# A change to a kernel

A Trainium2 kernel in raw Bass. Each change is traced through the code before it is run; then its result is given, and at the end why.

## The inputs

From the reference program:

~~~python
kernel_name = 'mk_xattn_ffn_d1_seqx_r8_f4d3d4'
~~~

The reference program's inputs, by name, type and shape:

~~~text
x: float32 [64, 64, 256]
ctx_512: float32 [64, 64, 64]
L0_xattn_Wq: float32 [2048, 256]
L0_xattn_w_kc_q: float32 [16, 128, 192]
L0_xattn_w_kc_kv: float32 [16, 128, 64]
L0_xattn_W_qr: float32 [16, 192, 64]
L0_xattn_W_kr: float32 [16, 64, 64]
L0_xattn_Wo: float32 [256, 2048]
L0_ffn_w1: float32 [1024, 256]
L0_ffn_w2: float32 [256, 1024]
~~~

## The kernel

This version passes the check below. Parts that the changes do not touch are left out, as marked.

~~~python
from contextlib import ExitStack
import numpy as np
import concourse.bass as bass
from concourse import mybir
F32 = mybir.dt.float32
F32R = mybir.dt.float32r
BF16 = mybir.dt.bfloat16
I32 = mybir.dt.int32
ALU = mybir.AluOpType
ACT = mybir.ActivationFunctionType
AX = mybir.AxisListType
P = 128
B, S, D = 64, 64, 256
L, DC = 64, 64
H, K = 16, 128
DCQ, R = 192, 64
F = 1024
HP = H // 2
KC = D // P
FC = F // P
NT = B * S // P
BB = 4
NB = B // BB
TB = BB * S
SLOTS = HP * 2
MAGIC = 1.5 * 2.0 ** 23
# ... lines 27 to 30 left out
NG = NT // GT
GR = 4
GB = 4
RSTD_STEPS = 4
PART = 8
# ... lines 36 to 42 stand in the diff
    with ExitStack() as ctx:
        place = [(nc.sbuf_base + 63) // 64 * 64]
# ... lines 45 to 51 left out
        xs = sb("xs", [P, NT, D], F32)
        ah = sb("ah", [P, KC, H * DC], F32R)
        al = sb("al", [P, KC, H * DC], F32R)
# ... lines 55 to 58 left out
        ones = sb("ones", [P, P], F32)
        w1q = sb("w1q", [P, KC, F], BF16)
        w2q = sb("w2q", [P, FC, D], BF16)
        st6 = sb("st6", [P, 4, 6], F32)
        mv = sb("mv", [P, NT, 2], F32)
        rstd = sb("rstd", [P, NT], F32)
        nmean = sb("nmean", [P, NT], F32)
        xsum = sb("xsum", [P, NT], F32)
        c1 = sb("c1", [P, NT], F32)
        nw = [sb(f"nw{i}", [P, NT], F32) for i in range(2)]
        mhalf = sb("mhalf", [P, 4], F32)
        fw = [sb(f"fw{i}", [P, 4], F32) for i in range(3)]
        gm, c2 = [sb(n, [P, NT], F32) for n in ("gm", "c2")]
        stat, amax, scl = [sb(n, [P, NB + 2, 4], F32) for n in ("stat", "amax", "scl")]
        wfactor = sb("wfactor", [P, 2], F32)
        level = sb("level", [P, 4], F32)
        warm = sb("warm", [P, NB + 4], F32)
        warm2 = sb("warm2", [P, NB + 4], F32)
# ... lines 77 to 79 left out
        wscale = sb("wscale", [P, 2], F32)
        base = place[0]
        at = [base]
        kvn = sb("kvn", [P, NT + 1, DC], F32, at)
        kvs = sb("kvs", [P, NT, DC], F32, at)
        kvt = sb("kvt", [P, KR, P], F32, at)
        xh = sb("xh", [P, 2, KC, TB], F32R, at)
        xl = sb("xl", [P, 2, KC, TB], F32R, at)
# ... lines 88 to 98 left out
        rb = sb("rb", [P, 2, 512], F32, at)
# ... lines 100 to 106 left out
        xqt = sb("xqt", [P, 2, KC, P], BF16, at)
# ... lines 108 to 120 left out
        kv_s = sb("kv_s", [P, NT, DC], F32, at)
        at_s = sb("at_s", [P, HP, D], F32, [late - 2 * 2 * 512 * 4])
        em_s = sb("em_s", [P, 2, P], F32, [ffn - 2 * D * 4 - KC * P * 4])
# ... lines 124 to 131 left out
        w1_s = sb("w1_s", [P, KC, F], F32, at)
        w2_s = sb("w2_s", [P, FC, D], F32, at)
# ... lines 134 to 139 left out
        rinv_d = nc.dram_tensor("rinv_d", [2, 2, 2, 512], F32, kind="Internal").ap()
        names = []
        names += """qr_k_loaded0 qr_k_loaded1 kr_loaded wq_loaded0 wq_loaded1 kv_loaded kv_rest_loaded turn_loaded ident_loaded em_loaded
            x_loaded0 x_loaded1 x_loaded2 x_loaded3 x_loaded4 x_loaded5 x_loaded6 x_loaded7 wkv_loaded w1_loaded w2_loaded wo_loaded kv_swapped shift_rows0 shift_rows1
# ... lines 144 to 150 stand in the diff
            g_scale_steps norm_steps g_scaled g_rounded products0 products1 outputs0 outputs1 kvt_turned kvt_copied""".split()
        sem = {n: ctx.enter_context(nc.semaphore(n)) for n in names}
        def at_least(e, s, value):
            if value > 0:
                e.wait_ge(s, value)
        def statistics(dve, first, last):
            for t in range(first, last + 1):
                if t < last:
                    if t >= 4:
                        dve.wait_ge(sem["bn_means"], t - 3)
                    if t % 4 == 0:
                        dve.wait_ge(sem[f"x_loaded{t // 4}"], 16)
                    dve.bn_stats(st6[:, t % 4, :], xs[:, t, :]).then_inc(sem["bn_stats"], 1)
                if t > first:
                    dve.wait_ge(sem["bn_stats"], t)
                    dve.bn_aggr(mv[:, t - 1, :], st6[:, (t - 1) % 4, :]).then_inc(sem["bn_means"], 1)
        def reciprocal_deviations(pool, part):
            c = slice(4 * part, 4 * part + 4)
            n = part * RSTD_STEPS
            pool.wait_ge(sem["bn_means"], 4 * part + 4)
            pool.tensor_scalar(nw[0][:, c], mv[:, c, 1], EPS_LN, 1.0, ALU.add, ALU.mult).then_inc(sem["rstd_steps"], 1)
            pool.tensor_scalar(nw[1][:, c], mv[:, c, 0], -1.0, 0.0, ALU.mult, ALU.add).then_inc(sem["rstd_steps"], 1)
            pool.wait_ge(sem["rstd_steps"], n + 1)
            pool.tensor_tensor(rstd[:, c], nw[0][:, c], mhalf[:, :], ALU.pow).then_inc(sem["rstd_steps"], 1)
            pool.wait_ge(sem["rstd_steps"], n + 3)
            pool.tensor_tensor(nmean[:, c], nw[1][:, c], rstd[:, c], ALU.mult).then_inc(sem["rstd_steps"], 1)
        hd = DC // 2
        def rope(e, part, done):
# ... lines 179 to 181 left out
            def wide(t):
                return t.unsqueeze(1).to_broadcast([P, PART, t.shape[-1]])
            e.tensor_tensor(kvn[:, c, :], kv_s[:, c, :], wide(turn[:, 0:DC]), ALU.mult).then_inc(done, 1)
            e.tensor_tensor(r[:, :, 0:hd], kv_s[:, c, hd:DC], wide(turn[:, DC:DC + hd]), ALU.mult).then_inc(done, 1)
            e.tensor_tensor(r[:, :, hd:DC], kv_s[:, c, 0:hd], wide(turn[:, DC + hd:2 * DC]), ALU.mult).then_inc(done, 1)
            e.wait_ge(done, n + 3)
            return e.tensor_tensor(kvn[:, c, :], kvn[:, c, :], r, ALU.add)
# ... lines 189 to 192 left out
        def tile(t):
            return 0 <= t < NT
        def turns(n):
            return range(4 * ((n + 2) // 4), 4 * ((n + 2) // 4) + 4) if n % 4 == 2 and n + 2 < NT else ()
# ... lines 197 to 235 left out
        def last_factors(queue, hh):
            hs, rows = slice(hh * HP, hh * HP + HP), slice(R * hh, R * hh + R)
            queue.dma_start(wk_b[rows, :, :], wk_t[P:DCQ, hs, :]).then_inc(sem[f"qr_k_loaded{hh}"], 16)
            queue.dma_start(wqr_b[rows, :, :], wqr[P:DCQ, hs, :]).then_inc(sem[f"qr_k_loaded{hh}"], 16)
        def norm_x(pool, t):
            at_least(pool, sem["xt_made"], t // 2)
            if t % 4 == 0:
                pool.wait_ge(sem["rstd_steps"], (t // 4 + 1) * RSTD_STEPS)
            pool.tensor_scalar(xn[:, t % 2, :], xs[:, t, :], rstd[:, t:t + 1], nmean[:, t:t + 1], ALU.mult, ALU.add).then_inc(sem["x_normed"], 1)
# ... lines 245 to 248 left out
        def x_t(pe, k):
            pe.wait_ge(sem["x_normed"], 2 * k + 2)
            free_bank(pe, "x", k)
            for c in range(KC):
# ... lines 253 to 259 left out
        with nc.Block() as block:
            @block.sync
            def _(sp):
                def shift_rows(u):
                    p = u % 2
                    sp.wait_ge(sem["row_maxima"], u + 1)
                    at_least(sp, sem["shifted"], 2 * (u - 1))
                    for gg in range(2):
                        sp.dma_start(shift[BB * gg:BB * gg + 2, p, :].bitcast(F32).rearrange("b (k s) -> b k s", s=32),
                                     nmax[:, p, 32 * gg:32 * gg + 32].bitcast(F32)).then_inc(sem[f"shift_rows{p}"], 16)
# ... lines 270 to 286 stand in the diff
                    sp.dma_start_transpose(xqt[:, t % 2, :, :], xq[:, t % 2, :]).then_inc(sem[f"xqt_turned{t % 2}"], 16)
                def turn_g(t):
                    sp.wait_ge(sem["g_rounded"], t + 1)
                    at_least(sp, sem[f"products{t % 2}"], t // 2)
                    sp.dma_start_transpose(qt[:, t % 2, :, :], qb[:, t % 2, :]).then_inc(sem[f"gqt_turned{t % 2}"], 16)
                def store(t):
                    sp.wait_ge(sem[f"outputs{t % 2}"], t // 2 + 1)
                    sp.dma_start(out[:, t, :], yo[:, t % 2, :]).then_inc(sem[f"out_stored{t % 2}"], 16)
                def factors(hh):
                    hs = slice(hh * HP, hh * HP + HP)
                    sp.dma_start(wqr_a[:, hs, :], wqr[0:P, hs, :]).then_inc(sem[f"qr_k_loaded{hh}"], 16)
                    sp.dma_start(wk_a[:, hs, :], wk_t[0:P, hs, :]).then_inc(sem[f"qr_k_loaded{hh}"], 16)
                def query_weights(hh):
                    hs = slice(hh * HP, hh * HP + HP)
                    sp.dma_start(wq_s[:, hs, :], wq[:, hs, :]).then_inc(sem[f"wq_loaded{hh}"], 16)
                def load_x(part):
                    c = slice(4 * part, 4 * part + 4)
                    sp.dma_start(xs[:, c, :], x[:, c, :]).then_inc(sem[f"x_loaded{part}"], 16)
                def swap_kv(part):
                    c = slice(PART * part, PART * part + PART)
                    sp.dma_start(kvs[0:DC, c, :], kvn[DC:P, c, :]).then_inc(sem["kv_swapped"], 16)
                    sp.dma_start(kvs[DC:P, c, :], kvn[0:DC, c, :]).then_inc(sem["kv_swapped"], 16)
                factors(0)
                sp.dma_start(turn[:, :], consts[:, 0:2 * DC]).then_inc(sem["turn_loaded"], 16)
                sp.dma_start(kv_s[:, 0:PART, :], kv[:, 0:PART, :]).then_inc(sem["kv_loaded"], 16)
                sp.dma_start(ident[:, :], consts[:, 2 * DC + 2 * BB * P:]).then_inc(sem["ident_loaded"], 16)
                last_factors(sp, 1)
                factors(1)
                load_x(0)
                query_weights(0)
                query_weights(1)
                sp.dma_start(em_s[:, :, :].rearrange("p b c -> p (b c)"), consts[:, 2 * DC:2 * DC + 2 * P]).then_inc(sem["em_loaded"], 16)
# ... lines 319 to 348 stand in the diff
                sp.wait_ge(sem["out_stored1"], 16 * (NT // 2))
            @block.gpsimd
            def _(pool):
                def ctx_lo(u, b):
                    pool.wait_ge(sem["ctx_hi"], 2 * u + b + 1)
# ... lines 354 to 356 left out
                def centre(t):
                    pool.wait_ge(sem["residuals"], t + 1)
                    if t == 0:
                        pool.wait_ge(sem["rope_done"], 3)
                    at_least(pool, sem["x_squared"], t - YR + 1)
                    at_least(pool, sem["x_maxima"], t - YR + 1)
                    at_least(pool, sem["x_scaled"], t - YR + 1)
                    pool.tensor_scalar(yc[:, t % YR, :], xs[:, t, :], -float(D), xsum[:, t:t + 1], ALU.mult, ALU.add).then_inc(sem["x_centred"], 1)
                def x_round(t):
                    pool.wait_ge(sem["x_scale_steps"], 2 * (t // 2 + 1))
                    at_least(pool, sem["x_rounded"], t)
                    pool.tensor_scalar(xa[:, :], yc[:, t % YR, :], c1[:, t:t + 1], MAGIC, ALU.mult, ALU.add).then_inc(sem["x_scaled"], 1)
                    pool.wait_ge(sem["x_scaled"], t + 1)
                    at_least(pool, sem[f"xqt_turned{t % 2}"], 16 * (t // 2))
                    pool.tensor_scalar(xq[:, t % 2, :], xa[:, :], 1.0, -MAGIC, ALU.mult, ALU.add).then_inc(sem["x_rounded"], 1)
                def g_round(t):
                    pool.wait_ge(sem["g_scale_steps"], 2 * (t + 1))
                    at_least(pool, sem["g_rounded"], t)
                    pool.tensor_scalar(tq[:, :], g[:, t % GB, :], c2[:, t:t + 1], MAGIC, ALU.mult, ALU.add).then_inc(sem["g_scaled"], 1)
                    pool.wait_ge(sem["g_scaled"], t + 1)
                    at_least(pool, sem[f"gqt_turned{t % 2}"], 16 * (t // 2))
                    pool.tensor_scalar(qb[:, t % 2, :], tq[:, :], 1.0, -MAGIC, ALU.mult, ALU.add).then_inc(sem["g_rounded"], 1)
                def norms(j):
                    halves = [(h, floor) for h, floor in ((0, LEAST1), (1, LEAST2)) if (j < NB, j >= 1)[h]]
                    c = slice(2 * halves[0][0], 2 * halves[-1][0] + 2)
                    v, r, t = fw[0], fw[1], fw[2]
                    done, n = sem["norm_steps"], norm_count(j) - 2 * len(halves) - 2
                    if j < NB:
                        pool.wait_ge(sem["x_squared"], 2 * j + 2)
                        pool.wait_ge(sem["x_maxima"], 2 * j + 2)
                        pool.wait_ge(sem["w_mean_steps"], 4)
                    if j >= 1:
                        pool.wait_ge(sem["g_squared"], 2 * j)
                        pool.wait_ge(sem["g_maxima"], 2 * j)
                        pool.wait_ge(sem["w_mean_steps"], 8)
                    at_least(pool, done, n)
                    for h, floor in halves:
                        pool.tensor_scalar(v[:, 2 * h:2 * h + 2], stat[:, j, 2 * h:2 * h + 2], floor, 1.0, ALU.max, ALU.mult).then_inc(done, 1)
                    n += len(halves)
                    pool.wait_ge(done, n)
                    pool.tensor_tensor(r[:, c], v[:, c], mhalf[:, c], ALU.pow).then_inc(done, 1)
                    pool.wait_ge(done, n + 1)
                    pool.tensor_tensor(t[:, c], r[:, c], amax[:, j, c], ALU.mult).then_inc(done, 1)
# ... lines 400 to 421 stand in the diff
                pool.memset(level[:, 0:2], -1.0 / 127.0).then_inc(sem["eps_set"], 1)
                pool.memset(level[:, 2:4], 1.0 / 127.0).then_inc(sem["eps_set"], 1)
# ... lines 424 to 426 left out
                reciprocal_deviations(pool, 0)
                for t in range(4):
                    norm_x(pool, t)
                reciprocal_deviations(pool, 1)
# ... lines 431 to 433 left out
                norm_x(pool, 4)
                norm_x(pool, 5)
                for n in range(LAST):
                    if n in (0, 1):
                        pool.wait_ge(sem["end_made"], 1)
# ... lines 439 to 461 stand in the diff
            @block.scalar
            def _(act):
                def q_out(k, b):
                    act.wait_ge(sem["queries"], 4 * k + b + 1)
                    at_least(act, sem["scores"], 2 * (k - 1))
                    act.activation(qf[:, k % 2, 2 * b:2 * b + 2, :], turn_bank("q", k, b).rearrange("p (h t) -> p h t", t=TB), ACT.Copy).then_inc(sem["q_copied"], 1)
# ... lines 468 to 471 left out
                def exp(u, b):
                    act.wait_ge(sem["shifted"], 2 * u + b + 1)
                    at_least(act, sem["contexts"], u - 1)
                    at_least(act, sem["quad_sums"], 2 * u + b - 3)
                    act.activation(pe32[:, u % 2, b, :], SB[b], ACT.Exp).then_inc(sem["exp_done"], 1)
                def ctx_hi(u, b):
                    act.wait_ge(sem["ctx_divided"], 2 * u + b + 1)
                    at_least(act, sem["projected"], u - 1)
                    act.activation(ch[:, u % 2, :, b * S:(b + 1) * S], cr[:, :, b * S:(b + 1) * S], ACT.Copy).then_inc(sem["ctx_hi"], 1)
# ... lines 481 to 487 stand in the diff
                    if half == 0:
                        act.wait_ge(sem["norm_steps"], norm_count(t // 2))
                        at_least(act, sem["g_scaled"], t - GB + 1)
                        at_least(act, sem["g_maxima"], t - GB + 1)
                        at_least(act, sem["g_squared"], t - GB + 1)
                    act.activation(g[:, t % GB, 512 * half:512 * half + 512], turn_bank("h", t, half), ACT.Gelu, scale=hscale(scl, t)).then_inc(sem["gelu_done"], 1)
# ... lines 494 to 500 stand in the diff
                    if part == 0:
                        act.wait_ge(sem[("w1_loaded", "w2_loaded")[k]], 16)
                    at_least(act, sem["w_abs_sums"], 4 * k + part)
                    act.activation(wabs_s[:, :], w, ACT.Abs, accum_out=wabs[:, k, part:part + 1]).then_inc(sem["w_abs_sums"], 1)
                def b_hi(q):
                    act.wait_ge(sem["b_made"], q + 1)
                    act.activation(bh[:, 2 * q:2 * q + 2, :], FOLD[q].rearrange("p (h d) -> p h d", d=D), ACT.Copy).then_inc(sem["b_hi_done"], 1)
# ... lines 508 to 529 left out
                act.activation(warm[:, NB + 3:NB + 4], ones[:, 0:1], ACT.Exp)
# ... lines 531 to 541 left out
                q_out(0, 0)
                a_hi(2)
                a_hi(3)
                q_out(0, 1)
                x_hi(act, 1)
                w_sum(0, 0)
                q_out(0, 2)
                w_sum(0, 1)
                q_out(0, 3)
                w_sum(0, 2)
                w_sum(0, 3)
                for n in range(LAST):
# ... lines 554 to 585 stand in the diff
                    if turns(n):
                        kvt_out((n + 2) // 4)
# ... lines 588 to 594 left out
                    if n % 2 == 0 and tile(n - 4):
                        act.activation(warm2[:, n // 2:n // 2 + 1], ones[:, 0:1], ACT.Gelu)
            @block.tensor
            def _(pe):
                def kv_t(m):
                    free_bank(pe, "k", m)
                    at_least(pe, sem["rope_done"], min((4 * m + 4) // PART, 3))
                    for i in range(4):
                        ins = pe.transpose(turn_bank("k", m)[:, i * P:(i + 1) * P], kvn[:, 4 * m + i:4 * m + i + 2, :].rearrange("p j d -> p (j d)"), ident[:, :])
                    ins.then_inc(sem["kvt_turned"], 1)
                def queries(k, b):
# ... lines 606 to 610 left out
                    for j in range(2):
                        o = turn_bank("q", k, b)[:, j * TB:(j + 1) * TB]
                        cols = slice((2 * b + j) * P, (2 * b + j + 1) * P)
                        for c in range(KC):
                            pe.matmul(o, ah[:, c, cols], xh[:, k % 2, c, :], start=(c == 0), stop=False)
                            pe.matmul(o, ah[:, c, cols], xl[:, k % 2, c, :], start=False, stop=False)
                            m = pe.matmul(o, al[:, c, cols], xh[:, k % 2, c, :], start=False, stop=(c == KC - 1))
# ... lines 618 to 632 left out
                def turned(u):
                    if u < NT:
# ... lines 635 to 642 left out
                    if u in (1, 3):
                        pe.wait_ge(sem["w_mean_steps"], 2 * u - 1)
                    pe.transpose(T[:, 0:P], red[:, u % 2, :], ident[:, :]).then_inc(sem["red_turned"], 1)
                def w_total(k):
                    pe.wait_ge(sem["w_abs_sums"], 4 * k + 4)
                    pe.wait_ge(sem["row_maxima"], 2 * k + 1)
                    at_least(pe, sem["rinv_steps"], 4 * k - 1)
                    pe.matmul(T[:, 2 * P + 4 * k:2 * P + 4 * k + 4], ones[:, :], wabs[:, k, :], start=True, stop=True).then_inc(sem["w_totals"], 1)
                def shifts(u):
                    pe.wait_ge(sem[f"shift_rows{u % 2}"], 32 * (u // 2 + 1))
                    if u == 0:
                        pe.wait_ge(sem["em_set"], 1)
                    for b in range(2):
                        pe.matmul(SB[b], em[:, b, :], shift[:, u % 2, :], start=False, stop=True, skip_group_check=True).then_inc(sem["shifted"], 1)
                def contexts(u):
                    pe.wait_ge(sem["exp_done"], 2 * u + 2)
                    if u % PART == 0:
                        pe.wait_ge(sem["kv_swapped"], 32 * (u // PART + 1))
                    at_least(pe, sem["ctx_divided"], 2 * u)
                    for b in range(2):
                        for gg in range(2):
                            src, dst = slice(64 * (gg ^ b), 64 * (gg ^ b) + 64), slice(64 * gg, 64 * gg + 64)
                            m = pe.matmul(CB[b][dst, :], (kvn, kvs)[gg][src, u, :], pe32[src, u % 2, b, :], start=True, stop=True, skip_group_check=True)
                    m.then_inc(sem["contexts"], 1)
# ... lines 667 to 673 stand in the diff
                        pe.matmul(O[:, 0:D], c_h, bh[:, hp, :], start=(hp == 0), stop=False)
                        pe.matmul(O[:, 0:D], c_h, bl[:, hp, :], start=False, stop=False)
                        m = pe.matmul(O[:, 0:D], c_l, bh[:, hp, :], start=False, stop=(hp == HP - 1))
                    if half == 1:
                        m.then_inc(sem["projected"], 1)
                def fold_out(q):
                    if q == 3:
                        pe.wait_ge(sem["b_lo_done"], 3)
# ... lines 682 to 685 left out
                                          skip_group_check=True)
                    m.then_inc(sem["b_made"], 1)
# ... lines 688 to 707 stand in the diff
                    m.then_inc(sem[f"products{t % 2}"], 1)
                def idle(out, times):
                    for i in range(times):
                        pe.matmul(out[:, 0:P], ones[:, :], ones[:, :], start=True, stop=True)
                def first_fold(hh):
                    pe.wait_ge(sem[f"qr_k_loaded{hh}"], 64)
                    for j in range(4):
                        for first in (True, False):
                            for e in range(2):
                                i, h = 2 * j + e, 8 * hh + 2 * j + e
                                rows = slice(R * hh, R * hh + R)
                                w, v = (wqr_a[:, h, :], wk_a[:, h, :]) if first else (wqr_b[rows, i, :], wk_b[rows, i, :])
# ... lines 720 to 722 left out
                def second_fold(hh):
# ... lines 724 to 726 left out
                    for j in range(4):
                        for e in range(2):
                            half, o = slice(R * e, R * e + R), 256 * hh + j * DC
                            m = pe.matmul(DB[e][:, o:o + DC], t_s[half, 4 * hh + j, :], wkr_s[half, 8 * hh + 2 * j + e, :],
# ... lines 731 to 752 left out
                def end_t():
                    free_bank(pe, "e")
                    pe.wait_ge(sem["const_set"], 2)
                    pe.transpose(turn_bank("e")[:, 0:P], kvn[:, NT - 1:NT + 1, :].rearrange("p j d -> p (j d)"), ident[:, :]).then_inc(sem["end_made"], 1)
# ... lines 757 to 764 left out
                kv_t(0)
# ... lines 766 to 781 left out
                for n in range(LAST):
# ... lines 783 to 787 left out
                    if n % 2 and tile(n - 5):
                        up(n - 5, 0)
# ... lines 790 to 830 stand in the diff
                        fold_out(0)
                        fold_out(1)
# ... lines 833 to 835 left out
            def _(dve):
# ... lines 837 to 843 left out
                def quadrant_sum(u, b):
# ... lines 845 to 847 left out
                    dve.tensor_reduce(red[:, (u + 1) % 2, 64 + 16 * b:80 + 16 * b], pe32[:, u % 2, b, :].rearrange("p (k s) -> p k s", s=32),
                                      AX.X, ALU.add, apply_transpose=True).then_inc(sem["quad_sums"], 1)
# ... lines 850 to 854 left out
                def row_sum(u):
                    hi = slice(64, 96)
                    dve.wait_ge(sem["red_turned"], u + 2)
                    dve.tensor_reduce(rs[hi, u % 2, :].rearrange("p (g s) -> p g s", s=32),
                                      T[hi, 0:P].rearrange("p (g a s) -> p g s a", g=2, a=2), AX.X, ALU.add).then_inc(sem["rinv_steps"], 1)
                    dve.wait_ge(sem["rinv_steps"], 2 * u + 1)
                    at_least(dve, sem[f"rinv_stored{u % 2}"], 32 * (u // 2))
                    dve.reciprocal(ri[hi, u % 2, :], rs[hi, u % 2, :]).then_inc(sem["rinv_steps"], 1)
# ... lines 863 to 869 stand in the diff
                def residual(t):
                    dve.wait_ge(sem["projected"], t + 1)
                    dve.scalar_tensor_tensor(out=xs[:, t, :], in0=O[:, 0:D], scalar=1.0, in1=xs[:, t, :], op0=ALU.mult, op1=ALU.add,
                                             accum_out=xsum[:, t:t + 1]).then_inc(sem["residuals"], 1)
                def x_max(t):
                    dve.wait_ge(sem["x_centred"], t + 1)
                    dve.tensor_reduce(hscale(amax, t), yc[:, t % YR, :], AX.X, ALU.max, apply_absolute_value=True).then_inc(sem["x_maxima"], 1)
                def x_scale(p):
                    c = slice(2 * p, 2 * p + 2)
                    dve.wait_ge(sem["x_maxima"], 2 * p + 2)
                    dve.scalar_tensor_tensor(out=gm[:, c], in0=amax[:, p, 0:2], scalar=FLOOR1, in1=level[:, 0:2], op0=ALU.max, op1=ALU.mult).then_inc(sem["x_scale_steps"], 1)
# ... lines 881 to 885 left out
                def g_scale(t):
                    c = slice(t, t + 1)
                    dve.wait_ge(sem["g_maxima"], t + 1)
                    dve.scalar_tensor_tensor(out=gm[:, c], in0=gscale(amax, t), scalar=FLOOR2, in1=level[:, 2:3], op0=ALU.max, op1=ALU.mult).then_inc(sem["g_scale_steps"], 1)
                    dve.wait_ge(sem["g_scale_steps"], 2 * t + 1)
                    dve.reciprocal(c2[:, c], gm[:, c]).then_inc(sem["g_scale_steps"], 1)
                def finish(t):
                    dve.wait_ge(sem[f"products{t % 2}"], t // 2 + 1)
                    dve.wait_ge(sem["norm_steps"], norm_count(t // 2 + 1))
                    at_least(dve, sem[f"out_stored{t % 2}"], 16 * (t // 2))
                    dve.scalar_tensor_tensor(out=yo[:, t % 2, :], in0=(O, T)[t % 2][:, D:2 * D], scalar=gscale(scl, t),
                                             in1=xs[:, t, :], op0=ALU.mult, op1=ALU.add).then_inc(sem[f"outputs{t % 2}"], 1)
                def w_means(k):
                    c = slice(k, k + 1)
                    dve.wait_ge(sem["w_totals"], k + 1)
                    dve.tensor_reduce(wtotal[:, c], T[:, 2 * P + 4 * k:2 * P + 4 * k + 4], AX.X, ALU.add).then_inc(sem["w_mean_steps"], 1)
                    dve.wait_ge(sem["w_mean_steps"], 4 * k + 1)
                    dve.tensor_scalar(wmean[:, c], wtotal[:, c], 1.0 / (F * D), EPS_Q, ALU.mult, ALU.max).then_inc(sem["w_mean_steps"], 1)
                    dve.tensor_scalar(wfactor[:, c], wtotal[:, c], 1.0 / (F * D * 127.0), EPS_Q / 127.0,
                                      ALU.mult, ALU.max).then_inc(sem["w_mean_steps"], 1)
                    dve.wait_ge(sem["w_mean_steps"], 4 * k + 2)
# ... lines 907 to 917 stand in the diff
                                      bh[:, 2 * q:2 * q + 2, :].bitcast(F32).rearrange("p h d -> p (h d)"), ALU.subtract).then_inc(sem["b_lo_done"], 1)
# ... lines 919 to 932 left out
                dve.tensor_copy(kvn[:, NT, :], kvn[:, 0, :]).then_inc(sem["first_turned"], 1)
                statistics(dve, 0, 4)
# ... lines 935 to 945 left out
                statistics(dve, 4, 6)
                a_lo(2)
                a_lo(3)
# ... lines 949 to 986 stand in the diff
                    if n == 0:
                        b_lo(0)
# ... lines 989 to 996 stand in the diff
    sin, cos = np.repeat(np.sin(a), 2, axis=-1), np.repeat(np.cos(a), 2, axis=-1)
# ... lines 998 to 1009 left out
def kernel(x, ctx_512, L0_xattn_Wq, L0_xattn_w_kc_q, L0_xattn_w_kc_kv, L0_xattn_W_qr, L0_xattn_W_kr, L0_xattn_Wo, L0_ffn_w1, L0_ffn_w2):
# ... lines 1011 to 1014 left out
    ins = {
        "x": lay(x, (NT, P, D), (1, 0, 2)),
# ... lines 1017 to 1029 left out
    aps["out"] = nc.dram_tensor("out", (P, NT, D), F32, kind="ExternalOutput").ap()
# ... lines 1031 to 1034 left out
~~~

## The check

Each version is built for the chip and then run in the instruction-level simulator with its race detector on. The run must end, and the outputs must be finite and agree with the reference within bounds. A version can fail by a data race, a semaphore race, a deadlock, NaN or inf, wrong values, a read of memory that it has not written, or a refusal by the build. The simulator fills memory that was never written with NaN and refuses most reads of bytes that still belong to an earlier tile.

## Change 1, to the kernel above

~~~diff
--- before.py
+++ after.py
@@ -36,7 +36,7 @@
 WARM = 16
 KR = 8
 YR = 4
-LAST = NT + 6
+LAST = NT + 5
 def norm_count(j):
     return sum(6 if 1 <= i < NB else 4 for i in range(j + 1))
 def build(nc, x, kv, wq, wk_t, wqr, wkr_t, wkv, wo_t, w1_t, w2_t, consts, out):
@@ -144,7 +144,7 @@
             rinv_stored0 rinv_stored1 rinv_spread xqt_turned0 xqt_turned1 gqt_turned0 gqt_turned1 out_stored0 out_stored1""".split()
         names += """const_set em_set eps_set t_made t_copied d_made d_act d_dve at_made at_act at_dve a_made a_hi a_lo_done first_steps first_turned
             rope_steps rope_done end_made end_copied bn_stats bn_means rstd_steps""".split()
-        names += """b_made b_hi_done b_lo_done w_abs_sums w_totals w_mean_steps w_rounded w2_rounded w_ternary""".split()
+        names += """b_made b_hi_done b_lo_done w_abs_sums w_totals w_mean_steps w_rounded w_ternary""".split()
         names += """x_normed xt_made xt_hi xt_lo queries q_copied scores quad_maxima red_turned row_maxima shifted exp_done
             quad_sums rinv_steps contexts ctx_divided ctx_hi ctx_lo projected residuals x_centred x_squared x_maxima""".split()
         names += """x_scale_steps x_scaled x_rounded hidden gelu_done g_squared g_maxima
@@ -270,17 +270,17 @@
                 def rinv_rows(u):
                     p = u % 2
                     sp.wait_ge(sem["rinv_steps"], 2 * u + 2)
-                    at_least(sp, sem["rinv_spread"], 32 * (u - 1))
+                    at_least(sp, sem["rinv_spread"], 16 * (u - 1))
                     for b in range(2):
-                        sp.dma_start(rinv_d[p, b, :, :].rearrange("g (k s) -> k g s", s=32),
+                        halves = rinv_d[p, :, b, :] if b == 0 else rinv_d[p, 1::-1, b, :]
+                        sp.dma_start(halves.rearrange("g (k s) -> k g s", s=32),
                                      ri[64 + 16 * b:64 + 16 * b + 16, p, :].rearrange("k (g s) -> k g s", s=32)).then_inc(sem[f"rinv_stored{p}"], 16)
                 def rinv_spread(u):
                     p = u % 2
                     sp.wait_ge(sem[f"rinv_stored{p}"], 32 * (u // 2 + 1))
                     at_least(sp, sem["ctx_divided"], 2 * u)
-                    for half in range(2):
-                        rows = rinv_d[p, :, :, :].rearrange("b g n -> (b g) n")[half:4 - half:3 - 2 * half, :]
-                        sp.dma_start(rb[64 * half:64 * half + 64, :, :], rows.partition_broadcast(64)).then_inc(sem["rinv_spread"], 16)
+                    rows = rinv_d[p, :, :, :].rearrange("h b n -> h (b n)").unsqueeze(1).to_broadcast([2, 64, 1024])
+                    sp.dma_start(rb[:, :, :].rearrange("(h q) b n -> h q (b n)", h=2), rows).then_inc(sem["rinv_spread"], 16)
                 def turn_x(t):
                     sp.wait_ge(sem["x_rounded"], t + 1)
                     at_least(sp, sem["hidden"], 2 * (t - 1))
@@ -319,30 +319,32 @@
                 load_x(1)
                 sp.wait_ge(sem["t_made"], 2)
                 sp.dma_start(w1_s[:, :, :], w1_t.rearrange("(a p) n -> p a n", p=P)).then_inc(sem["w1_loaded"], 16)
+                load_x(2)
                 sp.wait_ge(sem["first_turned"], 1)
                 swap_kv(0)
                 sp.dma_start(kv_s[:, PART:NT, :], kv[:, PART:NT, :]).then_inc(sem["kv_rest_loaded"], 16)
                 for n in range(LAST):
                     if n % 2 == 0 and tile(n - 5):
                         turn_g(n - 5)
-                    if n % 2 and tile(n - 7):
-                        store(n - 6)
-                        store(n - 7)
                     if tile(n):
                         shift_rows(n)
+                    if tile(n - 1):
+                        rinv_rows(n - 1)
+                    if n % 2 == 0 and tile(n - 4):
+                        turn_x(n - 4)
+                        turn_x(n - 3)
+                    if tile(n - 1):
+                        rinv_spread(n - 1)
                     if n == 0:
                         sp.dma_start(w2_s[:, :, :], w2_t.rearrange("(a p) n -> p a n", p=P)).then_inc(sem["w2_loaded"], 16)
-                    if 1 <= n < 7:
-                        load_x(n + 1)
+                    if 1 <= n < 6:
+                        load_x(n + 2)
                     if n in (3, 4, 5):
                         sp.wait_ge(sem["rope_done"], n - 2)
                         swap_kv(n - 2)
-                    if tile(n - 1):
-                        rinv_rows(n - 1)
-                        rinv_spread(n - 1)
-                    if n % 2 == 0 and tile(n - 4):
-                        turn_x(n - 4)
-                        turn_x(n - 3)
+                    if n % 2 == 0 and tile(n - 6):
+                        store(n - 6)
+                        store(n - 5)
                     if n % 2 and tile(n - 5):
                         turn_g(n - 5)
                 sp.wait_ge(sem["out_stored0"], 16 * (NT // 2))
@@ -400,22 +402,10 @@
                     pool.wait_ge(done, n + 2)
                     for h, floor in halves:
                         pool.tensor_scalar(scl[:, j, 2 * h:2 * h + 2], t[:, 2 * h:2 * h + 2], EPS_Q, wfactor[:, h:h + 1], ALU.max, ALU.mult).then_inc(done, 1)
-                def ternary_1():
-                    pool.wait_ge(sem["w_rounded"], 2)
-                    for c in range(KC):
-                        pool.tensor_scalar(w1q[:, c, :], w1_s[:, c, :], 1.0, -MAGIC, ALU.mult, ALU.add).then_inc(sem["w_ternary"], 1)
-                def ternary_2(step):
-                    for c in range(2):
-                        w = w2_s[:, 4 * c:4 * c + 4, :]
-                        if step == 0:
-                            pool.wait_ge(sem["w_mean_steps"], 8)
-                            pool.tensor_scalar(w, w, wscale[:, 1:2], 1.0, ALU.mult, ALU.min).then_inc(sem["w2_rounded"], 1)
-                        else:
-                            pool.wait_ge(sem["w2_rounded"], 2 * step - 1 + c)
-                        if step == 1:
-                            pool.tensor_scalar(w, w, -1.0, MAGIC, ALU.max, ALU.add).then_inc(sem["w2_rounded"], 1)
-                        if step == 2:
-                            pool.tensor_scalar(w2q[:, 4 * c:4 * c + 4, :], w, 1.0, -MAGIC, ALU.mult, ALU.add).then_inc(sem["w_ternary"], 1)
+                def ternary(k):
+                    pool.wait_ge(sem["w_rounded"], 2 * k + 2)
+                    w, q = ((w1_s, w1q), (w2_s, w2q))[k]
+                    pool.tensor_scalar(q[:, :, :], w[:, :, :], 1.0, -MAGIC, ALU.mult, ALU.add).then_inc(sem["w_ternary"], 1)
                 pool.memset(ones[:, :], 1.0).then_inc(sem["const_set"], 1)
                 pool.memset(mhalf[:, :], -0.5).then_inc(sem["eps_set"], 1)
                 pool.memset(kvn[:, NT - 1, :], 0.0).then_inc(sem["const_set"], 1)
@@ -439,23 +429,23 @@
                         rope(pool, n + 2, sem["rope_steps"]).then_inc(sem["rope_done"], 1)
                     if tile(n - 3):
                         centre(n - 3)
+                    if n % 2 == 0 and tile(n - 4):
+                        x_round(n - 4)
+                        x_round(n - 3)
+                    if n == 3 or n % 2 and 7 <= n < 17:
+                        reciprocal_deviations(pool, 2 if n == 3 else (n - 1) // 2)
+                    if n % 2 and tile(n + 5):
+                        norm_x(pool, n + 5)
+                        norm_x(pool, n + 6)
                     if tile(n - 2):
                         ctx_lo(n - 2, 0)
                         ctx_lo(n - 2, 1)
-                    if n % 2 == 0 and tile(n - 4):
-                        x_round(n - 4)
-                        x_round(n - 3)
                     if n % 2 == 0 and 0 <= (n - 4) // 2 <= NB:
                         norms((n - 4) // 2)
-                    if n % 2 and 3 <= n < 15:
-                        reciprocal_deviations(pool, (n + 1) // 2)
-                    if n % 2 and tile(n + 5):
-                        norm_x(pool, n + 5)
-                        norm_x(pool, n + 6)
                     if n == 2:
-                        ternary_1()
-                    if n in (2, 3, 5):
-                        ternary_2((0, 1, None, 2)[n - 2])
+                        ternary(0)
+                    if n == 5:
+                        ternary(1)
                     if n % 2 and tile(n - 5):
                         g_round(n - 5)
                         g_round(n - 4)
@@ -481,7 +471,7 @@
                 def square_x(t):
                     act.wait_ge(sem["x_centred"], t + 1)
                     at_least(act, sem["x_squared"], t)
-                    at_least(act, sem["g_squared"], t - 2 + t % 2)
+                    at_least(act, sem["g_squared"], t - 2)
                     act.activation(sqj[:, 0:D], yc[:, t % YR, :], ACT.Square, scale=float(D) ** -0.5, accum_out=hscale(stat, t)).then_inc(sem["x_squared"], 1)
                 def gelu(t, half):
                     act.wait_ge(sem["hidden"], 2 * t + half + 1)
@@ -494,7 +484,7 @@
                 def square_g(t):
                     act.wait_ge(sem["gelu_done"], 2 * t + 2)
                     at_least(act, sem["g_squared"], t)
-                    act.wait_ge(sem["x_squared"], min(t + 3 - t % 2, NT))
+                    act.wait_ge(sem["x_squared"], min(t + 3, NT))
                     act.activation(sqj[:, :], g[:, t % GB, :], ACT.Square, scale=float(F) ** -0.5, accum_out=gscale(stat, t)).then_inc(sem["g_squared"], 1)
                 def w_sum(k, part):
                     w = (w1_s[:, part // 2, 512 * (part % 2):512 * (part % 2) + 512], w2_s[:, 2 * part:2 * part + 2, :].rearrange("p a n -> p (a n)"))[k]
@@ -554,32 +544,33 @@
                     k, b = n // 2 + 1, 2 * (n % 2)
                     if n == 1:
                         b_hi(2)
+                    if tile(n - 3):
+                        square_x(n - 3)
                     if n % 2 and tile(n - 5):
-                        gelu(n - 5, 0)
-                        gelu(n - 5, 1)
-                    if tile(n - 2):
-                        ctx_hi(n - 2, 0)
-                    if n % 2 and tile(n - 5):
-                        gelu(n - 4, 0)
-                        gelu(n - 4, 1)
-                    if tile(n - 2):
-                        ctx_hi(n - 2, 1)
-                    if n % 2 and tile(n - 5) and tile(n):
-                        act.activation(warm[:, n // 2:n // 2 + 1], ones[:, 0:1], ACT.Exp)
-                    if k < NB:
+                        for t in (n - 5, n - 4):
+                            gelu(t, 0)
+                            gelu(t, 1)
+                    if n % 2 == 0 and k < NB:
                         q_out(k, b)
                     if n % 2 == 0 and tile(n - 5):
                         square_g(n - 5)
+                    if n % 2 == 0 and k < NB:
+                        q_out(k, b + 1)
+                    if tile(n - 2):
+                        ctx_hi(n - 2, 0)
+                        ctx_hi(n - 2, 1)
                     if n % 2 == 0 and n // 2 + 2 < NB:
                         x_hi(act, n // 2 + 2)
-                    if tile(n - 3):
-                        square_x(n - 3)
-                    if n % 2 == 0 and k < NB:
-                        q_out(k, b + 1)
+                    if n % 2 and tile(n - 5) and tile(n):
+                        act.activation(warm[:, n // 2:n // 2 + 1], ones[:, 0:1], ACT.Exp)
+                    if n % 2 and k < NB and not tile(n - 5):
+                        q_out(k, b)
                     if tile(n):
                         exp(n, 0)
                         exp(n, 1)
                     if n % 2 and k < NB:
+                        if tile(n - 5):
+                            q_out(k, b)
                         q_out(k, b + 1)
                     if n % 2 and tile(n - 5):
                         square_g(n - 5)
@@ -667,7 +658,7 @@
                 def project(u, half):
                     if half == 0:
                         pe.wait_ge(sem["ctx_lo"], 2 * u + 2)
-                        at_least(pe, sem["outputs0"], (u - 3) // 2)
+                        at_least(pe, sem["outputs0"], (u - 2) // 2)
                         at_least(pe, sem["residuals"], u)
                     for hp in range(half * HP // 2, (half + 1) * HP // 2):
                         c_h, c_l = ch[:, u % 2, hp, :], cl[:, u % 2, hp, :]
@@ -688,20 +679,20 @@
                 def up(t, half):
                     pe.wait_ge(sem[f"xqt_turned{t % 2}"], 16 * (t // 2 + 1))
                     if t == 0 and half == 0:
-                        pe.wait_ge(sem["w_ternary"], 2)
+                        pe.wait_ge(sem["w_ternary"], 1)
                     free_bank(pe, "h", t, half)
                     for c in range(KC):
                         m = pe.matmul(turn_bank("h", t, half), xqt[:, t % 2, c, :], w1q[:, c, 512 * half:512 * half + 512], start=(c == 0), stop=(c == KC - 1))
                     m.then_inc(sem["hidden"], 1)
                 def down(t):
                     pe.wait_ge(sem[f"gqt_turned{t % 2}"], 16 * (t // 2 + 1))
-                    if t == 1:
-                        pe.wait_ge(sem["w_ternary"], 4)
+                    if t == 0:
+                        pe.wait_ge(sem["w_ternary"], 2)
                     if t % 2:
                         pe.wait_ge(sem["row_maxima"], min(t + 6, NT))
                         pe.wait_ge(sem["rinv_steps"], 2 * min(t + 4, NT - 1) + 1)
                     else:
-                        pe.wait_ge(sem["residuals"], min(t + 5, NT))
+                        pe.wait_ge(sem["residuals"], min(t + 4, NT))
                     at_least(pe, sem[f"outputs{t % 2}"], t // 2)
                     for c in range(FC):
                         m = pe.matmul((O, T)[t % 2][:, D:2 * D], qt[:, t % 2, c, :], w2q[:, c, :], start=(c == 0), stop=(c == FC - 1))
@@ -790,41 +781,37 @@
                         up(n - 5, 1)
                     if n % 2 == 0 and k < NB:
                         queries(k, b)
-                    if n % 2 and tile(n - 5):
-                        up(n - 4, 0)
                     if n <= NT:
                         turned(n)
                     if n % 2 and tile(n - 5):
+                        up(n - 4, 0)
                         up(n - 4, 1)
-                    if tile(n - 1):
-                        if n == 1:
-                            pe.wait_ge(sem["b_lo_done"], 2)
-                        contexts(n - 1)
                     if n % 2 and k < NB:
                         queries(k, b)
                     if n % 2 == 0 and n // 2 + 2 < NB:
                         x_t(pe, n // 2 + 2)
                     if k < NB:
                         queries(k, b + 1)
+                    if turns(n):
+                        kv_t((n + 2) // 4)
+                    if n % 2 == 0 and tile(n - 6):
+                        down(n - 6)
+                        down(n - 5)
                     if n == 0:
                         idle(CB[0], 8)
                     if n in (0, 2):
                         w_total(n // 2)
+                    if tile(n):
+                        shifts(n)
+                    if tile(n - 1):
+                        if n == 1:
+                            pe.wait_ge(sem["b_lo_done"], 2)
+                        contexts(n - 1)
                     if n == 2:
                         pe.wait_ge(sem["b_lo_done"], HP // 2)
-                    if n % 2 == 0 and tile(n - 2):
+                    if tile(n - 2):
                         project(n - 2, 0)
-                    if tile(n):
-                        shifts(n)
-                    if n % 2 and tile(n - 2):
-                        project(n - 2, 0)
-                    if tile(n - 2):
                         project(n - 2, 1)
-                    if turns(n):
-                        kv_t((n + 2) // 4)
-                    if n % 2 == 0 and tile(n - 6):
-                        down(n - 5)
-                        down(n - 6)
                     if n == 0:
                         pe.wait_ge(sem["wkv_loaded"], 16)
                         pe.wait_ge(sem["wo_loaded"], 16)
@@ -863,7 +850,7 @@
                 def divide(u, b):
                     if b == 0:
                         dve.wait_ge(sem["contexts"], u + 1)
-                        dve.wait_ge(sem["rinv_spread"], 32 * (u + 1))
+                        dve.wait_ge(sem["rinv_spread"], 16 * (u + 1))
                         at_least(dve, sem["ctx_lo"], 2 * u)
                     dve.tensor_tensor(cr[:, :, b * S:(b + 1) * S], CB[b].rearrange("p (h s) -> p h s", s=S),
                                       rb[:, b, :].rearrange("p (h s) -> p h s", s=S), ALU.mult).then_inc(sem["ctx_divided"], 1)
@@ -907,11 +894,12 @@
                     dve.reciprocal(wscale[:, c], wmean[:, c]).then_inc(sem["w_mean_steps"], 1)
                     dve.wait_ge(sem["w_mean_steps"], 4 * k + 4)
                 def ternary(n):
-                    if n == 0:
-                        dve.tensor_scalar(w1_s[:, :, :], w1_s[:, :, :], wscale[:, 0:1], 1.0, ALU.mult, ALU.min).then_inc(sem["w_rounded"], 1)
+                    k, w = n // 2, (w1_s, w2_s)[n // 2]
+                    if n % 2 == 0:
+                        dve.tensor_scalar(w[:, :, :], w[:, :, :], wscale[:, k:k + 1], 1.0, ALU.mult, ALU.min).then_inc(sem["w_rounded"], 1)
                     else:
-                        dve.wait_ge(sem["w_rounded"], 1)
-                        dve.tensor_scalar(w1_s[:, :, :], w1_s[:, :, :], -1.0, MAGIC, ALU.max, ALU.add).then_inc(sem["w_rounded"], 1)
+                        dve.wait_ge(sem["w_rounded"], n)
+                        dve.tensor_scalar(w[:, :, :], w[:, :, :], -1.0, MAGIC, ALU.max, ALU.add).then_inc(sem["w_rounded"], 1)
                 def b_lo(q):
                     dve.wait_ge(sem["b_hi_done"], q + 1)
                     dve.tensor_tensor(bl[:, 2 * q:2 * q + 2, :].rearrange("p h d -> p (h d)"), FOLD[q],
@@ -949,38 +937,41 @@
                 x_lo(dve, 1)
                 statistics(dve, 6, 8)
                 for n in range(LAST):
-                    if n % 2 and tile(n - 7):
-                        finish(n - 6)
-                        finish(n - 7)
+                    if tile(n - 3):
+                        residual(n - 3)
                     if tile(n):
                         quadrant_max(n, 0)
                         quadrant_max(n, 1)
-                    if tile(n - 2):
-                        divide(n - 2, 0)
-                        divide(n - 2, 1)
+                    if tile(n - 3):
+                        x_max(n - 3)
                     if n % 2 == 0 and tile(n - 4):
-                        x_max(n - 3)
                         x_scale((n - 4) // 2)
                     if tile(n):
                         row_max(n)
                     if tile(n - 1):
                         row_sum(n - 1)
+                    if tile(n - 2):
+                        divide(n - 2, 0)
+                        divide(n - 2, 1)
+                    if n % 2 == 0 and tile(n - 6):
+                        finish(n - 6)
+                        finish(n - 5)
                     if n in (0, 2):
                         w_means(n // 2)
-                    if n < 2:
-                        ternary(n)
+                    if n in (0, 1, 3, 4):
+                        ternary((0, 1, None, 2, 3)[n])
                     if n == 1:
                         b_lo(2)
                     if n % 2 == 0 and n // 2 + 2 < NB:
                         x_lo(dve, n // 2 + 2)
-                    if n % 2 and tile(n - 3):
-                        x_max(n - 3)
                     if n % 2 and tile(n - 5):
                         for t in (n - 5, n - 4):
                             g_max(t)
                             g_scale(t)
-                    if n % 2 == 0 and 2 <= n < 14:
-                        statistics(dve, 4 + 2 * n, 8 + 2 * n)
+                    if n in (1, 2):
+                        statistics(dve, 6 + 2 * n, 8 + 2 * n)
+                    if n % 2 == 0 and 6 <= n < 16:
+                        statistics(dve, 2 * n, 2 * n + 4)
                     if tile(n):
                         quadrant_sum(n, 0)
                         quadrant_sum(n, 1)
@@ -989,8 +980,6 @@
                         b_lo(1)
                     if n == 1:
                         b_lo(3)
-                    if tile(n - 2):
-                        residual(n - 2)
 def _constants():
     inv = (1.0 / np.float32(10000.0) ** (np.arange(0, DC, 2, dtype=np.float32) / np.float32(DC))).astype(np.float32)
     a = np.arange(L, dtype=np.float32)[:, None] * inv[None, :]
~~~

### Trace

1. The hunks in order, without judgement.
 - `LAST` goes from NT+6 = 38 to 37. `w2_rounded` leaves the names.
 - SP: `rinv_rows` writes `rinv_d[p, h, b]` with h reversed for b=1. `rinv_spread` is one DMA into `rb`, so its counts go from 32 to 16 per u. The order of turn_x, spread, load_x and store changes.
 - Pool: w2's ternary steps become one op per matrix; x_round, norm_x and reciprocal_deviations move.
 - ACT: the `sqj` waits of `square_x`/`square_g` change, and square_x, q_out, ctx_hi and exp are reordered.
 - PE: `project` and `down` waits change; kv_t, down, shifts, contexts and project are reordered.
 - DVE: `divide` waits 16(u+1); `ternary` covers both matrices; residual goes first at n-3; finish moves to even n, before x_lo; the statistics ranges change.

2. rinv data. Formerly rows `[half:4-half:3-2*half]` of (b g) gave half 0: (b0,g0),(b1,g1), and half 1: (b0,g1),(b1,g0). Now b=0 stores h=g, and `1::-1` for b=1 stores g0 at h=1 and g1 at h=0. Reading `h (b n)` gives the same four rows, so the values agree.

3. Is the destination `"(h q) b n -> h q (b n)"` legal? Its second dim steps one partition. The Trainium skill's DMA page warns that an SBUF-side pattern whose non-leading dim steps whole partitions builds and runs but mis-addresses on the chip. Whether the builder folds h and q into 128 partitions, or the simulator models the chip's reading, is not printed. This stays a possible wrong-value fault, not a settled one.

4. rinv counts. Spread(u) waits `ctx_divided` 2u, so divide(u-1) has run and spread(u-1) had completed; only one spread is in flight, and 16(u+1) means all of it. `rinv_rows(u)` waits 16(u-1), which is spread(u-2), the last reader of that half of `rinv_d`. Closed.

5. Ternary. DVE runs steps 0,1,2,3 at n=0,1,3,4, with means at n=0 and 2. `w_rounded` reaches 2 at n=1 and 4 at n=4. Pool waits 2 at n=2 and 4 at n=5. `w_ternary` is 1, then 2; up(0) needs 1 and down(0), now first, needs 2. Closed.

6. Statistics. Tiles 8–10 at n=1, 10–12 at n=2, then 12–16 at n=6 up to 28–32 at n=14. Part 2 at n=3 needs `bn_means` 12. Parts 3..7 at n=7..15 need 16..32, each made one trip earlier. `x_loaded2` comes from the load before the loop. norm_x(12) at n=7 follows part 3. Closed.

7. `sqj`. At n, square_x(n-3) waits `g_squared` n-5, which is square_g(n-6) at n-1. square_g(n-5) waits `x_squared` n-2, made earlier in the same trip; at n=36 the min gives 32. These order both writers without a cycle.

8. O and T. At n=6 down(0) waits residuals 4: residual(3) runs first in DVE's n=6 after project(3) at PE n=5. down(1) waits row_maxima 7 and rinv_steps 11: row_max(6) and row_sum(5) precede finish. project(4) waits outputs0 1, which is finish(0). For u=5 the wait is still 1. So O has no writer beside a reader. The odd-t waits inside `turned` are left out, though down(1) is still issued in trip 6.

9. Last trip, n=36: turn_g(31), down(30), down(31), finish and store of 30 and 31. All 32 tiles are stored, so 37 trips suffice.

10. Turning banks. SB[0], SB[1], CB[0] and CB[1] each take 512 fp32 columns, a whole 2 KiB bank; O uses 0:D and D:2D, and T is read up to 2D, whole banks as well. Scores, contexts, O and T are live together, so six of the eight banks are held and two remain for `turn_bank`. The definitions of `turn_bank` and `free_bank` are left out, but two banks are all that the printed shapes leave.

11. The order of takes at an even n with n % 4 == 2, such as n=6, where k = 4: `queries(4,0)`, `x_t(5)`, `queries(4,1)`, `kv_t(2)`. The relative order is as before. With two banks kv_t(2) reuses x_t(5)'s bank and must wait for its readers, x_hi on ACT and x_lo on DVE. The body of x_lo is left out; b_lo, its printed counterpart, reads the fold's PSUM together with the rounded copy, and a low part needs the full-precision value.

12. Can x_lo(5) run before kv_t(2)? DVE at n=6 issues
`finish(n - 6)`, `finish(n - 5)`, and only later `x_lo(dve, n // 2 + 2)`.
finish(0) begins with `dve.wait_ge(sem[f"products{t % 2}"], t // 2 + 1)`, products0 ≥ 1. That increment is from down(0). PE at n=6 now issues
`kv_t((n + 2) // 4)` and after it `down(n - 6)`, `down(n - 5)`.
So PE stands at kv_t(2), waiting for x_lo(5); DVE stands at finish(0), waiting for down(0), which is behind kv_t(2) in PE's stream. Neither advances.

13. Does something break the cycle? At n=2 kv_t(1) meets no finish, because tile(-4) is false, so that trip passes. n=6 is the first trip with x_t, kv_t and finish together; 8 < NT and 5 < NB = 16 keep all three active. In the old order finish ran only on odd n, and at an even n x_lo waited for no down; kv_t also preceded down there, harmlessly. The move of finish to even trips in front of x_lo closes the loop.

14. The other bank waits at odd n, say 7: up(2,0) and up(2,1) take banks of trip 6, and up(3,0), up(3,1), queries(4,2), queries(4,3) wait for gelu(2,0), gelu(2,1), gelu(3,0), gelu(3,1). ACT issues all four gelus before ctx_hi(5) and exp(7), and q_out(4,2) may follow exp(7) because queries(4,3) does not need it. No second cycle here.

15. Weighing. The finish/x_lo against kv_t/down cycle comes at n=6 on every schedule, resting on two turning banks and on x_lo reading PSUM, both strongly implied by printed shapes and names. The partition-splitting DMA of step 3 is only possible, and is a matter of values if it is one. The forecast is a hang: PE in kv_t(2) and DVE in finish(0), each waiting for the other.

Verdict before the run: it deadlocks (chance of passing: 27 in 100).

### Result

The version was refused by the build.

~~~text
AssertionError: Cannot rearrange SBTensorHandle or PSumTensorHandle across different partitions
  line 1020, in kernel: build(nc, **aps)
  line 261, in build: @block.sync
  line 337, in _: rinv_spread(n - 1)
  line 283, in rinv_spread: sp.dma_start(rb[:, :, :].rearrange("(h q) b n -> h q (b n)", h=2), rows).then_inc(sem["rinv_spread"], 16)
~~~

## Trying a fix

Step 3 questioned this destination. The build settles it: at line 283 `rearrange("(h q) b n -> h q (b n)", h=2)` splits the 128 partitions of `rb`. One DMA per partition half, as before, avoids that split; its two 16s restore both waits on `rinv_spread` to multiples of 32.

~~~diff
--- before.py
+++ after.py
@@ -271,5 +271,5 @@
                     p = u % 2
                     sp.wait_ge(sem["rinv_steps"], 2 * u + 2)
-                    at_least(sp, sem["rinv_spread"], 16 * (u - 1))
+                    at_least(sp, sem["rinv_spread"], 32 * (u - 1))
                     for b in range(2):
                         halves = rinv_d[p, :, b, :] if b == 0 else rinv_d[p, 1::-1, b, :]
@@ -280,6 +280,6 @@
                     sp.wait_ge(sem[f"rinv_stored{p}"], 32 * (u // 2 + 1))
                     at_least(sp, sem["ctx_divided"], 2 * u)
-                    rows = rinv_d[p, :, :, :].rearrange("h b n -> h (b n)").unsqueeze(1).to_broadcast([2, 64, 1024])
-                    sp.dma_start(rb[:, :, :].rearrange("(h q) b n -> h q (b n)", h=2), rows).then_inc(sem["rinv_spread"], 16)
+                    for half in range(2):
+                        sp.dma_start(rb[64 * half:64 * half + 64, :, :], rinv_d[p, half, :, :].partition_broadcast(64)).then_inc(sem["rinv_spread"], 16)
                 def turn_x(t):
                     sp.wait_ge(sem["x_rounded"], t + 1)
@@ -851,5 +851,5 @@
                     if b == 0:
                         dve.wait_ge(sem["contexts"], u + 1)
-                        dve.wait_ge(sem["rinv_spread"], 16 * (u + 1))
+                        dve.wait_ge(sem["rinv_spread"], 32 * (u + 1))
                         at_least(dve, sem["ctx_lo"], 2 * u)
                     dve.tensor_tensor(cr[:, :, b * S:(b + 1) * S], CB[b].rearrange("p (h s) -> p h s", s=S),
~~~

Each DMA now names 64 partitions by slice and reads the [2, 512] rows of its half, so the refusal goes and the counts match. The cycle of step 12 was hidden and remains. A like one likely comes at n=2: `kv_t(1)` precedes `w_total(1)`, while `w_means(1)` precedes `x_lo(dve, 3)`. A deadlock is the likelier outcome. Chance of passing: 14 in 100.

The patched version deadlocked.

~~~text
DeadlockException: Deadlock detected!
simulate(): machine quiescent with 9 timeline(s) still parked — deadlock:
  Core 0: DVE waits for PE, PE waits for DVE.
  Core 0: DVE is stuck at I-6670 (TensorReduce, kernel.py:888): w_totals (Sem161) is 1 and must be >= 2. PE I-3585 (Matmult, kernel.py:641) would add 1, but comes 6 instructions after I-3577, where PE is stuck.
  Core 0: PE is stuck at I-3577 (EventSemaphore, just before kernel.py:594): xt_lo (Sem168) is 3 and must be >= 4. DVE I-6678 (TensorTensor, kernel.py:258) would add 1, but comes 5 instructions after I-6670, where DVE is stuck; 12 more instructions would add to it.
[cut]
~~~

### A second try, on top of the first

The first cause was right: the build accepts the patched DMA, and the hidden cycle now shows. DVE waits in `w_means(1)` for w_totals 2, from `w_total(1)`; PE stands six instructions earlier at `kv_t(1)`, waiting for xt_lo 4, which `x_lo(dve, 3)` adds behind `w_means(1)`. The change moved `kv_t` in front of `w_total` in trip 2. At n=6 the same slip would recur as in step 12: `finish(0)` precedes `x_lo(dve, 5)` and needs `down(0)`, behind `kv_t(2)`. A repair must issue `x_lo` ahead of both waits. Putting it right after the divides cures both: `x_hi(act, n // 2 + 2)` follows `ctx_hi(n - 2, 1)`, which needs only those divides. Moving `kv_t` back would undo the change's PE order. The message is cut after its PE line.

~~~diff
--- before.py
+++ after.py
@@ -954,4 +954,6 @@
                         divide(n - 2, 0)
                         divide(n - 2, 1)
+                    if n % 2 == 0 and n // 2 + 2 < NB:
+                        x_lo(dve, n // 2 + 2)
                     if n % 2 == 0 and tile(n - 6):
                         finish(n - 6)
@@ -963,6 +965,4 @@
                     if n == 1:
                         b_lo(2)
-                    if n % 2 == 0 and n // 2 + 2 < NB:
-                        x_lo(dve, n // 2 + 2)
                     if n % 2 and tile(n - 5):
                         for t in (n - 5, n - 4):
~~~

PE issues `x_t` before `kv_t`, and ACT reaches `x_hi` after q_out and ctx_hi, which need only queries and divides already ahead of the moved call. So xt_lo reaches 4 before `w_means(1)` and 6 before `finish(0)`. Waits and counts stay. The left-out lines of `x_lo`, `turned` and `free_bank` may still hide a race, as may the reversed slice in `rinv_rows`; these are the lesser risk. Chance of passing: 77 in 100.

The patched version passed the check.

The run confirms both repairs for the check; the patched version was not run on a chip. It cures both faults and gives up the single spread DMA and the place of `finish` before `x_lo`. "Must" is too strong: `w_total` ahead of `kv_t` would also open trip 2. Nor do `ctx_hi` and `q_out` need only divides and queries: `ctx_hi` has `at_least(act, sem["projected"], u - 1)`, and `q_out` has `at_least(act, sem["scores"], 2 * (k - 1))`. The n=6 cycle leans on left-out bank turns and was not tested alone.

## Why change 1 failed

Two rules decide. The first is the builder's: an SBUF or PSUM handle may not be rearranged across partitions. The Trainium skill's DMA page gives the chip's related rule, that the DGE takes the partition from dim 0 only and applies later steps inside that partition's row. Before the change each half of `rb` was a plain slice of dim 0, and the reordering of rows stood on the DRAM side.

The second is a rule of order: each engine's waits hold back everything later in its own stream, so two streams that each place the other's release behind their own wait never move. Before the change PE issued `w_total` before `kv_t`, so DVE could pass `w_means(1)` and go on to `x_lo`. At even n no `finish` stood before `x_lo` either. With `x_lo` right after the divides, PE gets its release whatever `w_means` and `finish` of the same trip still wait for.

On a chip. The build refuses this version, so no program exists and nothing reaches a chip.

The trace in hindsight. Step 3 asked the right question, quoted the operand and cited the right page, then left it as "a possible wrong-value fault". It did not weigh a refusal by the builder, although the check lists one among the ways to fail. `rb`, printed as `[P, 2, 512]`, already showed the split of the partition dim. Step 15 ranked a run-time cycle above step 3, though a refusal while tracing precedes any schedule.

The forecast of a hang was still right in kind once the refusal was gone, but the trip was wrong. Step 13 let n=2 pass because `kv_t(1)` "meets no finish". It looked for one partner only and missed `w_means(1)`, which also stands before `x_lo` on DVE, while step 1's own list of moved calls included kv_t. The deadlock run shows that `kv_t(1)` does wait for `x_lo(3)`, as step 11 inferred from shapes. Steps 12 and 15 describe the n=6 cycle, which no run reached by itself: the first deadlock came in trip 2, and the patched version removes both orders at once.

To carry over. When a change merges DMAs by rearranging an SBUF tensor, check first whether the pattern splits or regroups the partition dim, and weigh such a doubt as a build refusal before any run-time fault. When a call that waits for another engine moves, list every wait that stands before its release in that engine's stream, in each trip where the call occurs, not only the wait that the same change moved.
